# A change to a kernel

A Trainium2 kernel in Tile. Each change is traced through the code before it is run; then its result is given, and at the end why.

## The inputs

From the reference program:

~~~python
kernel_name = 'mk_adj_preln_d4_adj_256_99dc60'
~~~

The reference program's inputs, by name, type and shape:

~~~text
x: float32 [4096, 256]
adj: int32 [4096, 4096]
L0_gnn_positions: float32 [4096, 3]
L0_gnn_curv_feats: float32 [4096, 6]
L0_gnn_W: float32 [256, 256]
L0_gnn_a_l: float32 [8, 32]
L0_gnn_a_r: float32 [8, 32]
L0_gnn_Wc: float32 [8, 6]
L0_gnn_gate: float32 []
L1_gnn_W: float32 [256, 256]
L1_gnn_b_W: float32 [256]
L1_gnn_a_vec: float32 [512]
L1_gnn_b_a: float32 [1]
L2_gnn_W: float32 [256, 256]
L2_gnn_a: float32 [512, 1]
L2_gnn_wtrans: float32 [512, 256]
L3_gnn_W: float32 [4, 64, 256]
L3_gnn_b: float32 [4, 64]
~~~

## The kernel

This version passes the check below. Parts that the changes do not touch are left out, as marked.

~~~python
import math
from contextlib import ExitStack
import concourse.bass as bass
import concourse.tile as tile
from concourse import mybir
from concourse.masks import make_identity
from concourse._compat import with_exitstack
F32 = mybir.dt.float32
BF16 = mybir.dt.bfloat16
I32 = mybir.dt.int32
U32 = mybir.dt.uint32
FP16 = mybir.dt.float16
AF = mybir.ActivationFunctionType
OP = mybir.AluOpType
AX = mybir.AxisListType
PSUM = bass.MemoryType.PSUM
DRAM = bass.MemoryType.DRAM
P = 128
C = 256
# ... lines 20 to 23 left out
K3 = 4
# ... lines 25 to 56 left out
):
    nc = tc.nc
    N = x_in.shape[0]
    NT = N // P
    NG = N // R
    GP = P // R
    CH = min(N, 1024)
# ... lines 64 to 67 left out
    const = ctx.enter_context(tc.tile_pool(name="const", bufs=1))
    small = ctx.enter_context(tc.tile_pool(name="small", bufs=4))
    xpool = ctx.enter_context(tc.tile_pool(name="xpool", bufs=1))
    dram = ctx.enter_context(tc.tile_pool(name="scratch", bufs=1, space=DRAM))
    x = xpool.tile([P, NT, C], F32, name="x")
    step = min(NT, 8)
# ... lines 74 to 78 left out
    ident = const.tile([P, P], F32, name="ident")
# ... lines 80 to 95 left out
    def norm_transposed(hT, rows=None):
        with tc.tile_pool(name="ln", bufs=3) as ln, tc.tile_pool(
# ... lines 98 to 101 left out
                st = ln.tile([P, nc.vector.BN_STATS_DIM], F32, name="st")
# ... lines 103 to 124 left out
    def project(pool, v, hT, w_t, bias=None):
# ... lines 126 to 145 left out
    def attend(s, v, o_ps, ps_t, work, share=False):
# ... lines 147 to 172 left out
        tiles, steps, nmax, den = {}, {}, {}, {}
# ... lines 174 to 205 left out
    with tc.tile_pool(name="l0", bufs=1) as l0:
# ... lines 207 to 245 left out
        with tc.tile_pool(name="l0s", bufs=1) as l0s, tc.tile_pool(
            name="l0ps", bufs=1, space=PSUM
        ) as l0ps, tc.tile_pool(name="l0pv", bufs=2, space=PSUM) as l0pv:
# ... lines 249 to 255 left out
                ps = l0ps.tile([P, P], BF16, name="pt")
# ... lines 257 to 305 left out
        with tc.tile_pool(name="l0w", bufs=2) as l0w, tc.tile_pool(
            name="l0_s", bufs=2, space=PSUM
        ) as ps_s, tc.tile_pool(
            name="l0_t", bufs=2, space=PSUM
        ) as ps_t, tc.tile_pool(name="l0_o", bufs=1, space=PSUM) as ps_o:
# ... lines 311 to 334 left out
                    ps = ps_s.tile([P, CH], F32, name="ps")
# ... lines 336 to 379 left out
        ps = ps_pool.tile([P, NT], F32, name="pq")
# ... lines 381 to 396 left out
    with tc.tile_pool(name="l1", bufs=1) as l1:
# ... lines 398 to 400 left out
        with tc.tile_pool(name="l1s", bufs=1) as l1s, tc.tile_pool(
            name="l1ps", bufs=1, space=PSUM
        ) as l1ps, tc.tile_pool(name="l1pv", bufs=2, space=PSUM) as l1pv:
# ... lines 404 to 430 left out
        with tc.tile_pool(name="l1w", bufs=2) as l1w, tc.tile_pool(
            name="l1_t", bufs=3, space=PSUM
        ) as ps_t, tc.tile_pool(
            name="l1_o", bufs=2, space=PSUM
        ) as ps_o:
            def scores1(t):
                e = load_edges(l1w, t)
                s = l1w.tile([P, N], F32, name="s", bufs=3)
                def fill(c):
                    cols = slice(c * CH, (c + 1) * CH)
# ... lines 441 to 450 left out
    with tc.tile_pool(name="l2", bufs=1) as l2:
# ... lines 452 to 456 left out
        with tc.tile_pool(name="l2s", bufs=1) as l2s, tc.tile_pool(
            name="l2ps", bufs=1, space=PSUM
        ) as l2ps, tc.tile_pool(name="l2pv", bufs=2, space=PSUM) as l2pv:
# ... lines 460 to 469 left out
        with tc.tile_pool(name="l2w", bufs=2) as l2w, tc.tile_pool(
            name="l2_t", bufs=3, space=PSUM
        ) as ps_t, tc.tile_pool(
            name="l2_o", bufs=1, space=PSUM
        ) as ps_o:
            now = {}
            def scores2(i):
# ... lines 477 to 481 left out
                def fill(c):
                    cols = slice(c * CH, (c + 1) * CH)
# ... lines 484 to 520 left out
    with tc.tile_pool(name="l3", bufs=1) as l3:
        v = l3.tile([P, NT, C], F32, name="v3")
        vT = l3.tile([P, KC, N], F32, name="vT")
        with tc.tile_pool(name="l3s", bufs=1) as l3s, tc.tile_pool(
            name="l3pv", bufs=2, space=PSUM
        ) as l3pv:
# ... lines 527 to 531 left out
            for ko in range(KC):
                def to_vt(b, ps, ko=ko):
                    nc.scalar.activation(
                        vT[:, ko, b * 512 : (b + 1) * 512], ps, AF.Identity,
                        bias=b3p_s[:, ko : ko + 1], scale=1.0,
# ... lines 537 to 539 left out
        with tc.tile_pool(name="l3w", bufs=2) as l3w, tc.tile_pool(
            name="l3_s", bufs=2, space=PSUM
        ) as ps_s, tc.tile_pool(
            name="l3_t", bufs=2, space=PSUM
        ) as ps_t, tc.tile_pool(name="l3_o", bufs=2, space=PSUM) as ps_o:
            now = {}
            def scores3(i):
# ... lines 547 to 552 left out
                ko, at = divmod(k * D3, P)
                s = l3w.tile([P, N], F32, name="s", bufs=3)
                def fill(c):
                    cols = slice(c * CH, (c + 1) * CH)
                    ps = ps_s.tile([P, CH], F32, name="ps")
# ... lines 558 to 572 left out
            def products3(i, s, den):
                t, k = divmod(i, K3)
                cols = slice(k * D3, (k + 1) * D3)
# ... lines 576 to 582 left out
            pipelined(NT * K3, scores3, products3)
SEG = 16
KMAX = 24
PB = 2
RG = 4 * P
EC = 9
# ... lines 589 to 594 stand in the diff
FAR = 4096
FRACTION = 2.0**-13
OFF = -1.0e5
@with_exitstack
def gnn_lists(
    ctx: ExitStack,
# ... lines 601 to 624 left out
):
    nc = tc.nc
    N = x_in.shape[0]
    NT = N // P
    NB = NT
    HB = min(NB, 16)
    NH = NB // HB
    SB = P // SEG
    KP = HB * SB
# ... lines 634 to 639 stand in the diff
    dram = ctx.enter_context(tc.tile_pool(name="scratch", bufs=1, space=DRAM))
    nc.scalar.preload_act_table_set("natural_log_exp_and_others")
    def load(pool, src, name):
        t = pool.tile(list(src.shape), F32, name=name)
# ... lines 644 to 659 left out
    ident = const.tile([P, P], F32, name="ident")
    make_identity(nc, ident)
    number = const.tile([P, 1], I32, name="number")
    nc.gpsimd.iota(number, [[0, 1]], base=0, channel_multiplier=1)
    eps = const.tile([P, 1], F32, name="eps")
    nc.vector.memset(eps, EPS)
    ones = const.tile([P, P], F32, name="ones")
    nc.vector.memset(ones, 1.0)
    table0 = dram.tile([N, ROW0], F32, name="table0")
    table1 = dram.tile([N, ROW1], F32, name="table1")
    table2 = dram.tile([N, ROW1], F32, name="table2")
    table3 = dram.tile([N, ROW3], F32, name="table3")
    xs = [dram.tile([N, C], F32, name=f"x{i}") for i in (1, 2, 3)]
    rows_of = [dram.tile([P, EC * P], BF16, name=f"rows_of{t}") for t in range(NT)]
    ident_b = const.tile([P, P], BF16, name="ident_b")
# ... lines 675 to 682 stand in the diff
    inv = [const.tile([P, NT, n], F32, name=f"inv{i}") for i, n in enumerate((H0, 1, 2, K3))]
    bias1 = const.tile([P, C], F32, name="bias1")
    cst = const.tile([P, 1], F32, name="cst")
# ... lines 686 to 691 stand in the diff
        nc.scalar.activation(rstd, rstd, AF.Exp, scale=-0.5)
    def centred(work, xt, mv):
# ... lines 694 to 697 left out
        nc.vector.tensor_scalar(r, xt, mv[:, 0:1], 0.0, op0=OP.subtract, op1=OP.max)
# ... lines 699 to 705 left out
    def bank(pool, name, dtype=F32):
        t = pool.tile([P, 512], F32, name=name)
        return t if dtype == F32 else t.bitcast(dtype)
    def transposed(work, ps, h):
        pt = bank(ps, "pt")[:, :C].rearrange("p (k c) -> p k c", k=KC)
# ... lines 711 to 726 left out
    def split(first, second, third):
        nc.vector.tensor_sub(second, first, upper(first))
        nc.vector.tensor_sub(third, second, upper(second))
    def fetch(pool, src, shape, name, dtype=F32, bufs=3):
        a = pool.tile(shape, dtype, name=name, bufs=bufs)
        nc.sync.dma_start(a, src)
# ... lines 733 to 753 stand in the diff
        for i, (a, b) in enumerate(pairs):
            nc.tensor.matmul(o, lhsT=a, rhs=b, start=(i == 0), stop=(i == len(pairs) - 1))
    def heads(a, n):
        return a.rearrange("p k (h d) -> p k h d", h=n)
    def split_own(o, t, n):
        s = slice(t + 1 - n, t + 1)
        split(o[:, s, 0:1], o[:, s, 1:2], o[:, s, 2:3])
# ... lines 761 to 768 stand in the diff
    ) as ps_o:
        g = g_pool.tile([P, EC + 1, ROW0], F32, name="g").rearrange("p c k -> p (c k)")
        w0_s, w1_s, w2_s, b1_rep = (
            g[:, i * KC * C : i * KC * C + n].rearrange("p (k c) -> p k c", k=KC)
            for i, n in enumerate((KC * C, KC * C, KC * C, KC * P))
# ... lines 774 to 776 left out
        for i in range(2):
            enc.append(keep.tile([P, HB, KP], BF16, name=f"enc{i}"))
# ... lines 779 to 822 left out
        def through(dst, w_s, a_of):
            n = dst.shape[2]
            ps = bank(ps_t, "pt")[:, : KC * n].rearrange("p (k n) -> p k n", k=KC)
            for kc in range(KC):
                for ko in range(KC):
                    nc.tensor.matmul(
                        ps[:, kc, :], lhsT=w_s[:, ko, kc * P : (kc + 1) * P], rhs=a_of(ko),
# ... lines 830 to 832 left out
        seg_of = keep.tile([P, NH], F32, name="seg_of")
        edge = keep.tile([P, EC, KMAX + KX], FP16, name="edge")
        slot = keep.tile([P, KMAX + KX], F32, name="slot")
# ... lines 836 to 844 stand in the diff
        cv = keep.tile([P, NT, CF], F32, name="cv")
        bad = keep.tile([P, NT], F32, name="bad")
        keys = keep.tile([P, NT, KMAX], F32, name="keys")
        HALF = EC * P // 2
        def constants():
            nc.scalar.dma_start(cv, curv.rearrange("(t p) f -> p t f", p=P))
            nc.vector.tensor_copy(own0[:, :, 0, H0:], cv)
            for h in range(NH):
                nc.vector.tensor_scalar(
                    seg_of[:, h : h + 1], number, float(h * KP), float(1 << SEG), op0=OP.add, op1=OP.mult
                )
            nc.vector.memset(bad, 0.0)
        def constants_of_lists():
            diag_i = keep.tile([P, NT], I32, name="diag_i")
# ... lines 859 to 865 stand in the diff
                )
            edge_i = keep.tile([P, EC], I32, name="edge_i")
            nc.gpsimd.iota(edge_i, [[-P, EC]], base=HALF, channel_multiplier=-1)
            nc.vector.tensor_copy(edge, edge_i[:, :, None].to_broadcast([P, EC, KMAX + KX]))
# ... lines 870 to 876 stand in the diff
            nc.vector.tensor_copy(powers, powers.bitcast(F32))
            nc.gpsimd.affine_select(
                out=below, in_=ones, pattern=[[1, P]], compare_op=OP.is_gt, fill=0.0, base=0,
                channel_multiplier=-1,
            )
# ... lines 882 to 893 stand in the diff
            gate_s = load_row(keep, gate, EC * CF, "gate_s")
            nc.vector.tensor_scalar(wc_s, wc_s, gate_s, None, op0=OP.mult)
            nc.vector.tensor_copy(wc_b, wc_s[:, None, :].to_broadcast([EC * CF, EC, H0]))
            for base, step in ((0, 1), (CF - 1, -1)):
                nc.gpsimd.affine_select(
                    out=wc_b, in_=wc_b, pattern=[[-CF * step, EC], [0, H0]], compare_op=OP.is_ge,
                    fill=0.0, base=base, channel_multiplier=step,
# ... lines 901 to 951 left out
        def pack(r, k):
            m = masks.pop((r, k))
            for i in range(PB):
                b = k * PB + i
                h, at = divmod(b, HB)
# ... lines 957 to 986 left out
        of0 = [{} for _ in range(NT)]
        rstd0 = {}
        def norm0(t):
            q, i = divmod(t, 4)
            if i == 0:
                rstd0[q] = (
                    find.tile([P, 4, 2], F32, name="mv0"), find.tile([P, 4], F32, name="rstd0", bufs=3)
# ... lines 994 to 1012 left out
        def decode(key, cols, rest):
            t, n = key.shape[1:]
            def tmp(name, dtype=I32):
                return find.tile([P, t * n], dtype, name=f"{name}{n}", tag=f"{name}{n}", bufs=1)
# ... lines 1017 to 1035 left out
            nc.vector.scalar_tensor_tensor(
                rest, bits.rearrange("p (t k) -> p t k", k=n), 0.0,
                left.rearrange("p (t k) -> p t k", k=n), op0=OP.is_gt, op1=OP.mult,
            )
        lists = {}
        def fails(s, value, bound, op=OP.is_gt):
# ... lines 1042 to 1060 stand in the diff
            )
            nc.vector.tensor_scalar(
                more_i, more_i, SEG, 4, op0=OP.logical_shift_right, op1=OP.logical_shift_left
            )
            nc.vector.tensor_tensor(
                other, more_i[:, :, :, None].to_broadcast([P, n, 8, SEG]),
                col_no[:, None, None, :].to_broadcast([P, n, 8, SEG]), op=OP.add,
            )
            nc.vector.scalar_tensor_tensor(
                other, bit_i, 0.0, other, op0=OP.is_gt, op1=OP.mult
            )
# ... lines 1072 to 1121 stand in the diff
            st, both = of0[t]["st"], of0[t].pop("list")
            K = KMAX + KX
            pe = bank(ps_t, "pt")[:, : EC * K].rearrange("p (c k) -> p c k", c=EC)
            for c in range(EC):
                for i in range(2):
                    nc.tensor.matmul(
                        pe[:, c, :], lhsT=st[:, c * P : (c + 1) * P], rhs=both[:, i, :],
                        start=(i == 0), stop=False,
                    )
                nc.tensor.matmul(
# ... lines 1132 to 1149 stand in the diff
            b = of0[t]["b"] = bank(ps_b, "pb")
            pe = b[:, : (EC + 1) * V0].rearrange("p (c k) -> p c k", c=EC + 1)
            for c in range(EC + 1):
                for i in range(3):
                    lhs = ident_b if c == SELF else st[:, c * P : (c + 1) * P]
# ... lines 1155 to 1163 left out
            for a, b in ((0, 8), (8, EC)):
                pt = bank(ps_t, "pt", BF16)[:, : (b - a) * P].rearrange("p (c r) -> p c r", r=P)
# ... lines 1166 to 1186 left out
        def weigh0(t):
            g, e, b = of0[t]["g"], of0[t].pop("e"), of0[t].pop("b")
            K = EC + 1
# ... lines 1190 to 1213 left out
        def rows1(t):
# ... lines 1215 to 1217 left out
            nc.scalar.activation(row[:, 1:], pp[:, : C + 1], AF.Copy, scale=rstd)
            nc.scalar.activation(own[0][:, t, 0:1], pp[:, C + 1 :], AF.Identity, bias=cst, scale=rstd)
            store(tile_rows(table1, t), row)
            if t % 4 == 3:
                split_own(own[0], t, 4)
        plan = []
# ... lines 1224 to 1233 stand in the diff
        put(70, later_weights)
        for r in range(NR):
            for k in range(per_r):
                put(at_piece(r * per_r + k), piece, r, k)
                put(at_piece(r * per_r + k) + 2.5, pack, r, k)
        for t in range(NT):
            put(7 + t // 4 * 4 * T_ROWS, norm0, t)
            put(13 + t * T_ROWS, turn0, t)
            put(15.5 + t * T_ROWS, rows0, t)
        groups = [(q, GT) for q in range(0, NT, GT)]
        found = {}
        for q, n in groups:
            for t in range(q, q + n):
                last = at_piece((t // (RG // P) + 1) * per_r - 1) + 7 + 2.5 * (t % (RG // P))
                put(last, rank, t)
            put(last + 1, columns, q, n)
# ... lines 1250 to 1256 stand in the diff
            when = max(found[t] + 1.5 * (t % 4), begun[t] - AHEAD)
            put(when, mark, t)
            put(when + 4, find_edges, t)
# ... lines 1260 to 1265 stand in the diff
            put(w + 2, curve, t)
            put(w + 3, weigh0, t)
            put(w + 15, attend0, t)
# ... lines 1269 to 1279 stand in the diff
    ) as ps_s, tc.tile_pool(name="l_m", bufs=1, space=PSUM) as ps_m:
        total_s = kept.tile([P, C + K3], F32, name="total_s")
        def s_chunks(st):
            pt = ps_s.tile([P, EC + 7, P], BF16, name="s_ps")[:, :EC, :]
# ... lines 1284 to 1290 stand in the diff
                    of[t]["st"] = marked(work, t, 4)
                    store(rows_of[t], of[t]["st"])
                else:
# ... lines 1294 to 1309 stand in the diff
                pe = bank(ps_m, "pm")[:, : EC * 3]
                to_edges(pe.rearrange("p (c s) -> p c s", c=EC), st, upper(own_[:, t, :]))
                a = of["a"] = work.tile([P, EC + 1], F32, name="a")
                nc.vector.tensor_reduce(
                    a[:, :EC], pe.rearrange("p (c s) -> p c s", c=EC), AX.X, OP.add
                )
                nc.scalar.copy(a[:, SELF:], own_[:, t, 0:1])
# ... lines 1317 to 1323 left out
        with tc.tile_pool(name="l1_o", bufs=2, space=PSUM) as ps_o, tc.tile_pool(
            name="l1_t", bufs=2, space=PSUM
        ) as ps_t:
            def weigh1(t, of):
# ... lines 1328 to 1330 left out
                sw = of["sw"] = work.tile([P, EC + 1, P], F32, name="sw")
# ... lines 1332 to 1337 left out
            def attend1(t, of):
                sw, g = of.pop("sw"), of.pop("g")
# ... lines 1340 to 1352 left out
            def rows2(t, of):
                rstd = of.pop("rstd")
                row = rows12[t % len(rows12)]
                nc.scalar.activation(row[:, 1 : C + 1], of.pop("r"), AF.Copy, scale=rstd)
                pp = times(ps_t, of.pop("hT"), wcat2, 2)
                nc.vector.tensor_scalar(row[:, C + 1 :], pp[:, :1], rstd, None, op0=OP.mult)
                nc.vector.tensor_scalar(own[1][:, t, 0:1], pp[:, 1:], rstd, None, op0=OP.mult)
                store(tile_rows(table2, t), row)
# ... lines 1361 to 1367 stand in the diff
                ],
# ... lines 1369 to 1379 stand in the diff
        with tc.tile_pool(name="l2_o", bufs=1, space=PSUM) as ps_o, tc.tile_pool(
            name="l2_t", bufs=3, space=PSUM
        ) as ps_t:
            all_rows = kept.tile([P, C], F32, name="all_rows")
            nc.vector.memset(all_rows, 0.0)
            def weigh2(t, of):
                s = scores(of["g"], of.pop("a"))
# ... lines 1387 to 1417 stand in the diff
                scale = small.tile([P, 2], F32, name="scale")
                two = of["two"] = work.tile([P, 2, C], F32, name="two")
                for h, o in enumerate(of["o"]):
                    nc.vector.reciprocal(inv[2][:, t, h : h + 1], o[:, :1])
                nc.vector.tensor_scalar(scale, inv[2][:, t, :], sign, None, op0=OP.mult)
                for h, o in enumerate(of.pop("o")):
                    nc.scalar.activation(two[:, h, :], o[:, 1:], AF.Copy, scale=scale[:, h : h + 1])
            def turn_signed(t, of):
                two = of.pop("two")
                pt = bank(ps_t, "pt").rearrange("p (h k r) -> p h k r", h=2, k=KC)
# ... lines 1428 to 1454 left out
            def rows3(t, of):
# ... lines 1456 to 1460 left out
                store(tile_rows(table3, t), row)
                nc.vector.tensor_add(all_rows, all_rows, row)
                sq = work.tile([P, D3], F32, name="sq")
                for k in range(K3):
                    nc.scalar.activation(
# ... lines 1466 to 1472 stand in the diff
                ],
            )
            ps = bank(ps_m, "pm")[:, :C]
            nc.tensor.matmul(ps, lhsT=ones, rhs=all_rows, start=True, stop=True)
            nc.scalar.mul(total_s[:, :C], ps, math.e)
            nc.vector.memset(total_s[:, C:], N * math.e)
        with tc.tile_pool(name="l3_o", bufs=2, space=PSUM) as ps_o, tc.tile_pool(
            name="l3_v", bufs=3, space=PSUM
        ) as ps_v:
            def before3(t, of):
                st = of.pop("st")
                st_f = of["st_f"] = work.tile([P, EC * P], F32, name="st_f")
                nc.scalar.copy(st_f, st)
# ... lines 1486 to 1492 stand in the diff
                for a in range(0, EC, 2):
                    n = min(EC, a + 2) - a
                    pv = bank(ps_v, "pv").rearrange("p (k c) -> p k c", c=C)
                    for k in range(n):
                        nc.tensor.matmul(
                            pv[:, k, :], lhsT=st[:, (a + k) * P : (a + k + 1) * P],
# ... lines 1499 to 1509 left out
                w = bank(ps_m, "pm")[:, : K * K3].rearrange("p (k h) -> p k h", h=K3)
                nc.scalar.copy(w, s)
                nc.scalar.copy(g[:, :, C:], s)
                gh = heads(g[:, :, :C], K3)
                nc.vector.tensor_mul(gh, gh, w[:, :, :, None].to_broadcast([P, K, K3, D3]))
# ... lines 1515 to 1521 stand in the diff
                y = work.tile([P, K3, D3], F32, name="y")
                nc.vector.tensor_mul(
                    y, o[:, :C].rearrange("p (h d) -> p h d", h=K3),
                    inv[3][:, t, :, None].to_broadcast([P, K3, D3]),
                )
                nc.vector.scalar_tensor_tensor(
                    x, y.rearrange("p h d -> p (h d)"), 0.0, x, op0=OP.max, op1=OP.add
# ... lines 1529 to 1535 stand in the diff
            n_fit = kept.tile([P, len(inv)], F32, name="n_fit")
            for i, v in enumerate(inv):
                flat = v.rearrange("p t k -> p (t k)")
                nc.vector.tensor_scalar(fit[i], flat, LOW, None, op0=OP.is_gt)
                nc.vector.scalar_tensor_tensor(fit[i], flat, HIGH, fit[i], op0=OP.is_lt, op1=OP.mult)
                nc.vector.tensor_reduce(n_fit[:, i : i + 1], fit[i], AX.X, OP.add)
# ... lines 1542 to 1552 left out
def gnn_kernel(tc: tile.TileContext, a: dict, out: bass.AP):
    nc = tc.nc
    with tc.tile_pool(name="result", bufs=1, space=DRAM) as result:
# ... lines 1556 to 1625 left out
~~~

## The check

Each version is built for the chip and then run in the instruction-level simulator with its race detector on. The run must end, and the outputs must be finite and agree with the reference within bounds. A version can fail by a data race, a semaphore race, a deadlock, NaN or inf, wrong values, a read of memory that it has not written, or a refusal by the build. The simulator fills memory that was never written with NaN and refuses most reads of bytes that still belong to an earlier tile. Tile gives a tile its slot at its first write; tiles of one tag take their slots in the order in which the code first writes them, while other ready work may be reordered; a deadlock over slots is found when the kernel is built. The race detector takes semaphore waits and drains, with what follows from them, as order. Queue order serves between TensorE's matmuls and transposes, except in the row-tile case below; on another engine it does not order a compute instruction's write after an earlier compute instruction's read, whatever the distance. It also counts as data races, when nothing orders them, two engines on one PSUM bank and 32-partition quadrant, reads included; two matmuls from different row tiles of one tiling mode into one bank and quadrant; and two Pool instructions in which different Q7 cores both read or both write the same 16 partitions, the cores being counted from each operand's start partition. A wait on an engine's compute instruction covers its earlier compute instructions. Most reads of SBUF or PSUM bytes last written under another tensor's name are refused, padding included.

## Change 1, to the kernel above

~~~diff
--- before.py
+++ after.py
@@ -589,6 +589,8 @@
 HE = 5 * P
 SELF = EC
 KX = 8
+LATE = EC - 1
+EARLY = EC - 2
 G0, G1 = 5, 6
 ROW0, ROW1, ROW3 = C + H0 + CF, C + 2, C
 LOW, HIGH = 1.0e-34, 1.0e30
@@ -634,6 +636,7 @@
     NR = N // RG
     GT = min(NT, 4)
     MID = N // 2
+    NE = N - N // 8
     ctx.enter_context(tc.manual_schedule(engines={nc.tensor.engine}))
     const = ctx.enter_context(tc.tile_pool(name="const", bufs=1))
     small = ctx.enter_context(tc.tile_pool(name="small", bufs=4))
@@ -675,8 +678,8 @@
     sign = const.tile([P, 1], F32, name="sign")
     nbr = const.tile([P, NT, EC], U32, name="nbr")
     place = const.tile([P, EC * P], FP16, name="place")
-    minus = const.tile([P, NT], F32, name="minus")
-    degree = const.tile([P, NT], F32, name="degree")
+    minus = const.tile([P, NT, 2], F32, name="minus")
+    degree = const.tile([P, NT, 2], F32, name="degree")
     loop = const.tile([P, NT], F32, name="loop")
     own = [const.tile([P, NT, 3], F32, name=f"own{i}") for i in (1, 2)]
     self3 = const.tile([P, NT, K3], F32, name="self3")
@@ -686,6 +689,7 @@
     w3_s = const.tile([P, KC, C], F32, name="w3_s")
     wt_s = const.tile([P, 2 * KC, C], F32, name="wt_s")
     b3_s = const.tile([P, C], F32, name="b3_s")
+    g_pool = ctx.enter_context(tc.tile_pool(name="g", bufs=G0))
     rows12 = [const.tile([P, ROW1], F32, name=f"row12_{i}") for i in range(3)]
     def inverse(rstd, var):
         nc.scalar.activation(rstd, var, AF.Ln, bias=eps, scale=1.0)
@@ -733,21 +737,33 @@
         return a
     def marked(pool, t, bufs):
         off = pool.tile([P, EC * P], BF16, name="off", bufs=1)
-        nc.scalar.activation(off, place, AF.Abs, bias=minus[:, t : t + 1], scale=1.0)
+        nc.scalar.activation(off, place, AF.Abs, bias=minus[:, t, 0:1], scale=1.0)
         st = pool.tile([P, EC * P], BF16, name="st", bufs=bufs)
-        nc.vector.tensor_scalar(st, off, degree[:, t : t + 1], None, op0=OP.is_lt)
+        nc.vector.tensor_scalar(st, off, degree[:, t, 0:1], None, op0=OP.is_lt)
+        off = pool.tile([P, (EC - EARLY) * P], BF16, name="off_late", bufs=1)
+        nc.scalar.activation(off, place[:, EARLY * P :], AF.Abs, bias=minus[:, t, 1:2], scale=1.0)
+        late = st[:, EARLY * P :]
+        nc.vector.scalar_tensor_tensor(
+            late, off, degree[:, t, 1:2], late, op0=OP.is_lt, op1=OP.add
+        )
         return st
     def to_edges(pe, st, parts):
         for c in range(EC):
             nc.tensor.matmul(
                 pe[:, c, :], lhsT=st[:, c * P : (c + 1) * P], rhs=parts, start=True, stop=True
             )
-    def gather(t, g, table, width):
-        for c in range(EC):
+    def gather(t, g, table, width, chunks):
+        for c in chunks:
             nc.gpsimd.indirect_dma_start(
-                out=g[:, c, :width], out_offset=None, in_=table[:, :],
+                out=g[:, c, :width], out_offset=None, in_=table[: NE if c < EARLY else N, :],
                 in_offset=bass.IndirectOffsetOnAxis(ap=nbr[:, t, c : c + 1], axis=0),
             )
+    def gather_early(t, table, width, pool):
+        g = pool.tile([P, EC + 1, ROW0], F32, name="g")
+        gather(t, g, table, width, range(EARLY))
+        return g
+    def gather_late(t, g, table, width):
+        gather(t, g, table, width, range(EARLY, EC))
         nc.sync.dma_start(g[:, SELF, :width], tile_rows(table, t))
     def summed(o, s, g, width, first=()):
         pairs = list(first) + [(s[:, c, :], g[:, c, :width]) for c in range(EC)]
@@ -761,8 +777,8 @@
     with tc.tile_pool(name="keep", bufs=1) as keep, tc.tile_pool(
         name="find", bufs=2
     ) as find, tc.tile_pool(name="work0", bufs=2) as work, tc.tile_pool(
-        name="g0", bufs=G0
-    ) as g_pool, tc.tile_pool(name="a_k", bufs=2, space=PSUM) as ps_k, tc.tile_pool(
+        name="a_k", bufs=2, space=PSUM
+    ) as ps_k, tc.tile_pool(
         name="a_t", bufs=3, space=PSUM
     ) as ps_t, tc.tile_pool(name="a_b", bufs=2, space=PSUM) as ps_b, tc.tile_pool(
         name="a_o", bufs=1, space=PSUM
@@ -836,9 +852,18 @@
         col_no = keep.tile([P, SEG], I32, name="col_no")
         powers = keep.tile([P, SEG], I32, name="powers")
         below = keep.tile([P, P], F32, name="below")
+        up_to = keep.tile([P, P], F32, name="up_to")
+        second = keep.tile([P, 1], F32, name="second")
         room = keep.tile([P, 1], F32, name="room")
         from_ = keep.tile([P, 1], F32, name="from_")
         to = keep.tile([P, 1], F32, name="to")
+        floor = keep.tile([P, 1], F32, name="floor")
+        at = keep.tile([P, NT], F32, name="at")
+        at_late = keep.tile([P, NT], F32, name="at_late")
+        of_tile = keep.tile([P, NT, 2], F32, name="of_tile")
+        more = keep.tile([P, NT, 8], F32, name="more")
+        half_less = keep.tile([P, 1], F32, name="half_less")
+        last_col = keep.tile([P, EC], F32, name="last_col")
         noloop = keep.tile([P, NT], BF16, name="noloop")
         wc_b = keep.tile([EC * CF, EC, H0], F32, name="wc_b")
         own0 = keep.tile([P, NT, 3, H0 + CF], F32, name="own0")
@@ -859,7 +884,7 @@
             nc.scalar.dma_start(diag_i, diag)
             nc.vector.tensor_copy(ident_b, ident)
             place_i = keep.tile([P, P], I32, name="place_i")
-            nc.gpsimd.iota(place_i, [[2, P]], base=0, channel_multiplier=0)
+            nc.gpsimd.iota(place_i, [[2, P]], base=1 - 2 * HALF, channel_multiplier=0)
             for c in range(EC):
                 nc.gpsimd.tensor_scalar(
                     place[:, c * P : (c + 1) * P], place_i, float(2 * P * c), None, op0=OP.add
@@ -870,7 +895,10 @@
             slot_i = keep.tile([P, KMAX + KX], I32, name="slot_i")
             nc.gpsimd.iota(slot_i[:, :KMAX], [[1, KMAX]], base=-FAR, channel_multiplier=0)
             nc.gpsimd.iota(slot_i[:, KMAX:], [[1, KX]], base=-FAR, channel_multiplier=0)
-            nc.vector.tensor_copy(slot, slot_i)
+            nc.vector.tensor_scalar(slot, slot_i, 0.5, None, op0=OP.add)
+            nc.vector.memset(half_less, MID * FRACTION - 0.5)
+            nc.vector.memset(last_col[:, :EARLY], float(NE))
+            nc.vector.memset(last_col[:, EARLY:], float(N))
             nc.gpsimd.iota(col_no, [[1, SEG]], base=1, channel_multiplier=0)
             nc.vector.tensor_scalar(powers, col_no, 126.0, None, op0=OP.add)
             nc.vector.tensor_scalar(powers, powers, 23, None, op0=OP.logical_shift_left)
@@ -882,12 +910,21 @@
             nc.vector.tensor_scalar(
                 below[:, P // 2 :], below[:, P // 2 :], 1.0, None, op0=OP.subtract
             )
-            second = keep.tile([P, 1], F32, name="second")
+            nc.gpsimd.affine_select(
+                out=up_to, in_=ones, pattern=[[1, P]], compare_op=OP.is_ge, fill=0.0, base=0,
+                channel_multiplier=-1,
+            )
+            nc.vector.tensor_scalar(up_to, up_to, -1.0, None, op0=OP.mult)
             nc.vector.tensor_scalar(second, number, float(P // 2), None, op0=OP.is_ge)
             nc.vector.tensor_scalar(sign, second, -2.0, 1.0, op0=OP.mult, op1=OP.add)
-            nc.vector.tensor_scalar(room, second, float(EC * P), None, op0=OP.mult)
-            nc.vector.tensor_scalar(from_, second, float(EC * P - HE), None, op0=OP.mult)
+            nc.vector.tensor_scalar(room, second, float(HALF), float(-HALF), op0=OP.mult, op1=OP.add)
+            nc.vector.tensor_scalar(
+                from_, second, float(LATE * P - HE), float(-HALF), op0=OP.mult, op1=OP.add
+            )
             nc.vector.tensor_scalar(to, from_, float(HE), None, op0=OP.add)
+            nc.vector.tensor_scalar(
+                floor, second, float(-P), float(LATE * P - HALF), op0=OP.mult, op1=OP.add
+            )
             nc.vector.tensor_scalar(loop, diag_i, 0.0, None, op0=OP.is_gt)
             nc.vector.tensor_scalar(noloop, loop, 1.0, -OFF, op0=OP.subtract, op1=OP.mult)
             wc_s = load(keep, wc, "wc_s")
@@ -1042,19 +1079,17 @@
             nc.vector.scalar_tensor_tensor(bad[:, s], value, bound, bad[:, s], op0=op, op1=OP.add)
         def columns(q, n):
             s = slice(q, q + n)
-            fails(s, keys[:, s, KMAX - 1], 0.0)
             K = KMAX + KX
             def tmp(name, *shape):
                 return find.tile([P, GT, *shape], F32, name=name, bufs=1)[:, :n]
-            cols, rest, more = tmp("cols", K), tmp("rest", KMAX), tmp("more", 8)
+            cols, rest = tmp("cols", K), tmp("rest", KMAX)
             decode(keys[:, s, :], cols[:, :, :KMAX], rest)
             for i in range(n):
-                nc.vector.max(out=more[:, i, :], in_=rest[:, i, :])
-            fails(s, more[:, :, 7], 0.0)
+                nc.vector.max(out=more[:, q + i, :], in_=rest[:, i, :])
             more_i = find.tile([P, GT, 8], I32, name="more_i", bufs=1)[:, :n]
             bit_i = find.tile([P, GT, 8, SEG], I32, name="bit_i", bufs=1)[:, :n]
             other = tmp("other", 8, SEG)
-            nc.vector.tensor_copy(more_i, more)
+            nc.vector.tensor_copy(more_i, more[:, s, :])
             nc.vector.tensor_tensor(
                 bit_i, more_i[:, :, :, None].to_broadcast([P, n, 8, SEG]),
                 powers[:, None, None, :].to_broadcast([P, n, 8, SEG]), op=OP.bitwise_and,
@@ -1072,50 +1107,84 @@
             for i in range(n):
                 nc.vector.max(out=cols[:, i, KMAX:], in_=other[:, i].rearrange("p k s -> p (k s)"))
             fails(s, cols[:, :, K - 1], 0.0)
-            has = find.tile([P, GT, K], F32, name="has")[:, :n]
-            nc.vector.tensor_scalar(has, cols, 0.0, None, op0=OP.is_gt)
-            lasts = find.tile([P, GT], F32, name="lasts")[:, :n]
-            nc.vector.tensor_reduce(lasts, has[:, :, :KMAX], AX.X, OP.add)
-            nc.vector.tensor_reduce(degree[:, s], has, AX.X, OP.add)
+            is_ = find.tile([P, GT, 2, K], F32, name="is_")[:, :n]
+            for i, bound in enumerate((0.0, float(NE))):
+                nc.vector.tensor_scalar(is_[:, :, i, :], cols, bound, None, op0=OP.is_gt)
+            all_, lasts = tmp("all_", 2), find.tile([P, GT, 2], F32, name="lasts")[:, :n]
+            nc.vector.tensor_reduce(all_, is_, AX.X, OP.add)
+            nc.vector.tensor_reduce(lasts, is_[:, :, :, :KMAX], AX.X, OP.add)
+            nc.vector.tensor_sub(degree[:, s, 0], all_[:, :, 0], all_[:, :, 1])
+            nc.any.tensor_copy(degree[:, s, 1], all_[:, :, 1])
             both = find.tile([P, GT, 2, K], FP16, name="both")[:, :n]
             nc.vector.tensor_scalar(
                 both[:, :, 1, :], cols, float(-MID), FRACTION, op0=OP.add, op1=OP.mult
             )
-            lists[q] = (has, lasts, both)
+            lists[q] = (is_, lasts, both)
         def places(q, n):
             s = slice(q, q + n)
             K = KMAX + KX
-            has, lasts, both = lists.pop(q)
-            deg = degree[:, s]
-            ps = bank(ps_t, "pt")[:, : 2 * n].rearrange("p (a t) -> p a t", a=2)
-            nc.tensor.matmul(ps[:, 0, :], lhsT=below, rhs=deg, start=True, stop=True)
-            nc.tensor.matmul(ps[:, 1, :], lhsT=ones, rhs=deg, start=True, stop=True)
+            is_, lasts, both = lists.pop(q)
+            ps = bank(ps_t, "pt")[:, : 4 * n].rearrange("p (a t) -> p a t", a=4)
+            nc.tensor.matmul(ps[:, 0, :], lhsT=below, rhs=degree[:, s, 0], start=True, stop=True)
+            nc.tensor.matmul(ps[:, 1, :], lhsT=up_to, rhs=degree[:, s, 1], start=True, stop=True)
+            for i in range(2):
+                nc.tensor.matmul(ps[:, 2 + i, :], lhsT=ones, rhs=degree[:, s, i], start=True, stop=True)
             def tmp(name, *shape):
-                return find.tile([P, GT, *shape], F32, name=name)[:, :n]
-            at, end = tmp("at"), tmp("end")
-            nc.vector.tensor_scalar(at, ps[:, 0, :], room, None, op0=OP.add)
-            nc.vector.tensor_add(end, at, deg)
-            nc.vector.scalar_tensor_tensor(minus[:, s], at, -1.0, end, op0=OP.mult, op1=OP.subtract)
-            nc.vector.tensor_scalar(minus[:, s], minus[:, s], 1.0, None, op0=OP.add)
-            fails(s, ps[:, 1, :], float(EC * P))
-            fails(s, at, from_, OP.is_lt)
-            fails(s, end, to)
-            any_ = tmp("any_")
-            nc.vector.tensor_add(any_, deg, loop[:, s])
-            fails(s, any_, 0.5, OP.is_lt)
-            nc.vector.tensor_add(lasts, lasts, at)
-            place_ = tmp("place_", K)
-            for a, b, first in ((0, KMAX, at), (KMAX, K, lasts)):
+                return find.tile([P, GT, *shape], F32, name=name, bufs=1)[:, :n]
+            end, first, step = tmp("end"), tmp("first", 2), tmp("step", 2)
+            nc.vector.tensor_scalar(end, ps[:, 3, :], -1.0, float(HALF), op0=OP.mult, op1=OP.add)
+            nc.vector.tensor_scalar(
+                end, end, float(LATE * P - HALF), second, op0=OP.min, op1=OP.mult
+            )
+            nc.vector.scalar_tensor_tensor(
+                at[:, s], ps[:, 0, :], room, end, op0=OP.add, op1=OP.add
+            )
+            nc.vector.tensor_scalar(at_late[:, s], ps[:, 1, :], float(HALF), None, op0=OP.add)
+            nc.scalar.copy(of_tile[:, s, :], ps[:, 2:, :].rearrange("p a t -> p t a"))
+            for i, a in enumerate((at, at_late)):
+                nc.vector.scalar_tensor_tensor(
+                    minus[:, s, i], a[:, s], -2.0, degree[:, s, i], op0=OP.mult, op1=OP.subtract
+                )
+            nc.vector.tensor_sub(first[:, :, 0], at[:, s], lasts[:, :, 1])
+            nc.vector.tensor_sub(step[:, :, 0], at_late[:, s], first[:, :, 0])
+            nc.vector.tensor_sub(step[:, :, 1], lasts[:, :, 0], degree[:, s, 1])
+            nc.vector.tensor_add(first[:, :, 1], at[:, s], step[:, :, 1])
+            nc.vector.tensor_sub(step[:, :, 1], at_late[:, s], first[:, :, 1])
+            nc.vector.tensor_add(step[:, :, 1], step[:, :, 1], lasts[:, :, 1])
+            place_, late = tmp("place_", K), is_[:, :, 1, :]
+            for i, (a, b) in enumerate(((0, KMAX), (KMAX, K))):
+                shape = [P, n, b - a]
                 nc.vector.tensor_tensor(
-                    place_[:, :, a:b], first[:, :, None].to_broadcast([P, n, b - a]),
-                    slot[:, None, a:b].to_broadcast([P, n, b - a]), op=OP.add,
-                )
-            nc.vector.tensor_scalar(place_, place_, 0.5 - HALF, None, op0=OP.add)
+                    late[:, :, a:b], late[:, :, a:b], step[:, :, i : i + 1].to_broadcast(shape),
+                    op=OP.mult,
+                )
+                nc.vector.tensor_tensor(
+                    place_[:, :, a:b], first[:, :, i : i + 1].to_broadcast(shape),
+                    slot[:, None, a:b].to_broadcast(shape), op=OP.add,
+                )
+            nc.vector.tensor_add(place_, place_, late)
             nc.vector.scalar_tensor_tensor(
-                both[:, :, 0, :], has, float(FAR), place_, op0=OP.mult, op1=OP.add
+                both[:, :, 0, :], is_[:, :, 0, :], float(FAR), place_, op0=OP.mult, op1=OP.add
             )
             for i in range(n):
                 of0[q + i]["list"] = both[:, i]
+        def fits():
+            every = slice(0, NT)
+            def tmp(name):
+                return find.tile([P, NT], F32, name=name, bufs=1)
+            fails(every, keys[:, :, KMAX - 1], 0.0)
+            fails(every, more[:, :, 7], 0.0)
+            fails(every, at, from_, OP.is_lt)
+            fails(every, at_late, floor, OP.is_lt)
+            end, over, any_ = tmp("end_"), tmp("over"), tmp("any_")
+            nc.vector.tensor_add(end, at, degree[:, :, 0])
+            fails(every, end, to)
+            fails(every, of_tile[:, :, 0], float(LATE * P))
+            nc.vector.tensor_add(over, of_tile[:, :, 0], of_tile[:, :, 1])
+            fails(every, over, float(EC * P))
+            nc.vector.tensor_add(any_, degree[:, :, 0], degree[:, :, 1])
+            nc.vector.tensor_add(any_, any_, loop)
+            fails(every, any_, 0.5, OP.is_lt)
         def mark(t):
             of0[t]["st"] = marked(find, t, 7)
         def find_edges(t):
@@ -1132,18 +1201,18 @@
                     pe[:, c, :], lhsT=ident_b, rhs=edge[:, c, :], start=False, stop=True
                 )
             near = find.tile([P, EC, K], F32, name="near", bufs=1)
-            nc.scalar.copy(near, pe)
+            nc.scalar.activation(near, pe, AF.Abs, bias=half_less, scale=1.0)
+            to_col = find.tile([P, EC], F32, name="to_col")
+            nc.vector.tensor_reduce(to_col, near, AX.X, OP.min)
             nc.vector.scalar_tensor_tensor(
-                near, near, 0.5 + MID * FRACTION, near, op0=OP.is_le, op1=OP.mult
-            )
-            to_col = find.tile([P, EC], F32, name="to_col")
-            nc.vector.tensor_reduce(to_col, near, AX.X, OP.max)
-            nc.vector.tensor_scalar(to_col, to_col, -0.5, 1.0 / FRACTION, op0=OP.add, op1=OP.mult)
-            nc.vector.tensor_scalar(nbr[:, t, :], to_col, float(MID - 1), 0.0, op0=OP.add, op1=OP.max)
+                to_col, to_col, 1.0 / FRACTION, last_col, op0=OP.mult, op1=OP.min
+            )
+            nc.vector.tensor_scalar(nbr[:, t, :], to_col, -1.0, 0.0, op0=OP.add, op1=OP.max)
         def begin0(t):
             of0[t]["x"] = fetch(work, tile_rows(x_in, t), [P, C], "x", bufs=4)
-            g = of0[t]["g"] = g_pool.tile([P, EC + 1, ROW0], F32, name="g")
-            gather(t, g, table0, ROW0)
+            of0[t]["g"] = gather_early(t, table0, ROW0, g_pool)
+        def begin0_late(t):
+            gather_late(t, of0[t]["g"], table0, ROW0)
         V0 = H0 + CF
         def before0(t):
             st = of0[t].pop("st")
@@ -1224,10 +1293,10 @@
         def put(when, f, *a):
             plan.append((when, len(plan), f, a))
         per_r = NB // PB
-        T_PIECE, T_LATER, EARLY = 2.5, 2.5, 36
+        T_PIECE, T_LATER, FIRST = 2.5, 2.5, 36
         T_ROWS, T_TILE, AHEAD = 2.3, 11.5, 40
         def at_piece(i):
-            return 8 + T_PIECE * min(i, EARLY) + T_LATER * max(i - EARLY, 0)
+            return 8 + T_PIECE * min(i, FIRST) + T_LATER * max(i - FIRST, 0)
         put(0, constants)
         put(9, lambda: through(wcat0[:, :, C:], w0_s, lambda k: am[:, k, :]))
         put(20, constants_of_lists)
@@ -1250,7 +1319,7 @@
             put(last + 19, places, q, n)
             for t in range(q, q + n):
                 found[t] = last + 23
-        first = 17 + NT * T_ROWS
+        first = 17 + NE // P * T_ROWS
         begun = {}
         for t in range(NT):
             begun[t] = max(found[t] + 8, begun[t - 1] + T_TILE if t else first)
@@ -1260,6 +1329,7 @@
         for t in range(NT):
             w = begun[t] + 22
             put(begun[t], begin0, t)
+            put(max(begun[t] + 0.1, begun[0] + 12), begin0_late, t)
             put(w - 10, before0, t)
             put(w - 9, score0, t)
             put(w - 7.8, turn_d, t)
@@ -1269,11 +1339,12 @@
             put(w + 20, finish0, t)
             put(w + 24.6, turn1, t)
             put(w + 27, rows1, t)
+        put(found[NT - 1] + 20, fits)
         for _, _, f, a in sorted(plan, key=lambda p: p[:2]):
             f(*a)
         bad_1 = const.tile([P, 1], F32, name="bad_1")
         nc.vector.tensor_reduce(bad_1, bad, AX.X, OP.add)
-    with tc.tile_pool(name="g1", bufs=G1) as g_pool, tc.tile_pool(
+    with tc.tile_pool(name="g_more", bufs=G1 - G0) as g_more, tc.tile_pool(
         name="work", bufs=2
     ) as work, tc.tile_pool(name="kept", bufs=1) as kept, tc.tile_pool(
         name="l_s", bufs=1, space=PSUM
@@ -1284,7 +1355,7 @@
             for c in range(EC):
                 nc.tensor.transpose(pt[:, c, :], st[:, c * P : (c + 1) * P], ident_b)
             return pt
-        def run(table, width, room, x_of, steps, first=False):
+        def run(table, width, x_of, steps, first=False):
             of = [{} for _ in range(NT)]
             def loads(t):
                 if first:
@@ -1294,16 +1365,21 @@
                     of[t]["st"] = fetch(work, rows_of[t], [P, EC * P], "st", BF16, bufs=4)
                 of[t]["x"] = fetch(work, tile_rows(x_of, t), [P, C], "x", bufs=6)
             def begin(t):
-                g = of[t]["g"] = g_pool.tile([P, EC + 1, room], F32, name="g")
-                gather(t, g, table, width)
-            steps = [(-3, loads), (2 - G1, begin)] + [
+                of[t]["g"] = gather_early(t, table, width, g_more if t % G1 >= G0 else g_pool)
+            def begin_late(t):
+                gather_late(t, of[t]["g"], table, width)
+            def late_lag(t):
+                return -1 if t < 1 else -2 if t < 3 else -3
+            steps = [(-3, loads), (2 - G1, begin), (late_lag, begin_late)] + [
                 (lag, lambda t, f=f: f(t, of[t])) for lag, f in steps
             ]
-            lags = [lag for lag, _ in steps]
-            for r in range(min(lags), NT + max(lags)):
-                for lag, f in steps:
-                    if 0 <= r - lag < NT:
-                        f(r - lag)
+            rounds = {}
+            for lag, f in steps:
+                for t in range(NT):
+                    rounds.setdefault(t + (lag(t) if callable(lag) else lag), []).append((f, t))
+            for r in sorted(rounds):
+                for f, t in rounds[r]:
+                    f(t)
         def before12(own_):
             def before(t, of):
                 st = of.pop("st")
@@ -1361,7 +1437,7 @@
                 if t % 4 == 3:
                     split_own(own[1], t, 4)
             run(
-                table1, ROW1, ROW1, xs[0],
+                table1, ROW1, xs[0],
                 [
                     (0, weigh1), (2, finish1), (1, attend1), (2, turn2), (-1, before12(own[0])),
                     (2, rows2),
@@ -1369,11 +1445,13 @@
                 first=True,
             )
         HP = P // 2
+        HC = HE // P
+        S2 = LATE - HC
         def halves(a, step_c, step_h, inner):
             return [
                 bass.AP(
-                    tensor=a.tensor, offset=a.offset + h * (4 * step_c + step_h),
-                    ap=[a.ap[0], [step_c, 5]] + inner,
+                    tensor=a.tensor, offset=a.offset + h * (S2 * step_c + step_h),
+                    ap=[a.ap[0], [step_c, HC]] + inner,
                 )
                 for h in range(2)
             ]
@@ -1387,31 +1465,38 @@
                 w = work.tile([P, EC + 1, 2], F32, name="w2")
                 nc.scalar.activation(w[:, :, 0], s, AF.Exp)
                 nc.scalar.activation(w[:, :, 1], s, AF.Exp, scale=-1.0)
-                sw = of["sw"] = work.tile([P, 2, 6, 2, HP], F32, name="sw2")
+                sw = of["sw"] = work.tile([P, 2, HC + 2, 2, HP], F32, name="sw2")
+                st = of.pop("s")
                 for h, (s_h, w_h) in enumerate(
                     zip(
-                        halves(of.pop("s"), P, HP, [[0, 2], [1, HP]]),
+                        halves(st, P, HP, [[0, 2], [1, HP]]),
                         halves(w, 2, 0, [[1, 2], [0, HP]]),
                     )
                 ):
-                    nc.vector.tensor_mul(sw[:, h, :5], s_h, w_h)
+                    nc.vector.tensor_mul(sw[:, h, :HC], s_h, w_h)
+                both_signs = [P, 2, 2, HP]
+                nc.vector.tensor_mul(
+                    sw[:, :, HC],
+                    st[:, LATE, :].rearrange("p (h r) -> p h r", h=2)[:, :, None, :].to_broadcast(both_signs),
+                    w[:, LATE, :][:, None, :, None].to_broadcast(both_signs),
+                )
                 w_s = small.tile([P, 2], F32, name="w_s")
                 nc.vector.tensor_scalar(w_s, w[:, SELF, :], loop[:, t : t + 1], None, op0=OP.mult)
                 nc.vector.tensor_mul(
-                    sw[:, :, 5],
-                    ident.rearrange("p (h r) -> p h r", h=2)[:, :, None, :].to_broadcast([P, 2, 2, HP]),
-                    w_s[:, None, :, None].to_broadcast([P, 2, 2, HP]),
+                    sw[:, :, HC + 1],
+                    ident.rearrange("p (h r) -> p h r", h=2)[:, :, None, :].to_broadcast(both_signs),
+                    w_s[:, None, :, None].to_broadcast(both_signs),
                 )
             def attend2(t, of):
                 sw, g = of.pop("sw"), of.pop("g")
                 of["o"] = []
                 for h in range(2):
                     o = bank(ps_o, f"o{h}")[:, : C + 1]
-                    for i in range(6):
-                        c = SELF if i == 5 else 4 * h + i
+                    for i in range(HC + 2):
+                        c = (S2 * h + i, LATE, SELF)[max(i - HC + 1, 0)]
                         nc.tensor.matmul(
                             o, lhsT=sw[:, h, i].rearrange("p s r -> p (s r)"), rhs=g[:, c, : C + 1],
-                            start=(i == 0), stop=(i == 5),
+                            start=(i == 0), stop=(i == HC + 1),
                         )
                     of["o"].append(o)
             def signed2(t, of):
@@ -1466,7 +1551,7 @@
                         sq, row[:, k * D3 : (k + 1) * D3], AF.Square, accum_out=self3[:, t, k : k + 1]
                     )
             run(
-                table2, ROW1, ROW1, xs[1],
+                table2, ROW1, xs[1],
                 [
                     (0, weigh2), (1, signed2), (2, finish2), (0, attend2), (2, turn3), (1, turn_signed),
                     (2, rows3), (-1, before12(own[1])), (1, through_wt),
@@ -1486,7 +1571,7 @@
                 s = of["s"] = work.tile([P, EC, P], F32, name="s_f")
                 nc.scalar.copy(s, s_chunks(st))
             def weigh3(t, of):
-                g, st = of["g"], of.pop("st_f")
+                g, st = of["g"][:, :, : C + K3], of.pop("st_f")
                 K = EC + 1
                 v = work.tile([P, EC, C], F32, name="v", bufs=1)
                 s = work.tile([P, K, K3], F32, name="s3")
@@ -1515,7 +1600,7 @@
             def attend3(t, of):
                 g = of.pop("g")
                 o = of["o"] = bank(ps_o, "o")[:, : C + K3]
-                summed(o, of.pop("s"), g, C + K3, [(ident, total_s), (ident, g[:, SELF, :])])
+                summed(o, of.pop("s"), g, C + K3, [(ident, total_s), (ident, g[:, SELF, : C + K3])])
             def finish3(t, of):
                 o, x = of.pop("o"), of.pop("x")
                 nc.vector.reciprocal(inv[3][:, t, :], o[:, C:])
@@ -1529,7 +1614,7 @@
                 )
                 store(tile_rows(out, t), x)
             run(
-                table3, ROW3, C + K3, xs[2],
+                table3, ROW3, xs[2],
                 [(0, weigh3), (1, attend3), (-1, before3), (2, finish3)],
             )
             fit = [kept.tile([P, NT * v.shape[2]], F32, name=f"fit{i}") for i, v in enumerate(inv)]
~~~

### Trace

1. Diff in order.
- Constants LATE=8, EARLY=7, NE=N-N/8. `minus` and `degree` gain a last axis of 2.
- `g_pool` moves to the outer stack (5 slots of [P,10,ROW0]).
- `marked` adds tag `off_late` and a second pass on `st[:, 896:]`.
- Gathers split into chunks 0..6 over `table[:NE]` and chunks 7,8 over the whole table.
- `keep` gains `up_to`, `second`, `floor`, `at`, `at_late`, `of_tile`, `more`, `half_less`, `last_col`. The `place`, `slot`, `room` and `from_` offsets change.
- `columns`, `places` and `find_edges` are rewritten, and `fits` is new.
- The plan adds `begin0_late` and `fits`. `g_more` has 1 slot, and `run` gets a per-tile late lag.
- `weigh2` and `attend2` use HC=5, S2=3 and `sw2` with 7 blocks. Layer 3 slices g to C+K3.

2. Names. `EARLY` was a local of the scheduling code. It is now `FIRST` in both the assignment and `at_piece`, so the module constant stays visible to `gather`. `more` is no longer assigned in `columns`, and `at` is assigned locally only in `pack`, so both closures reach the `keep` tiles. `second` is created earlier and written before `sign`, `room`, `from_` and `floor` read it. No unbound name shows.

3. `marked`. `place` = 2x+1-1152 for position x, magnitude at most 1151, exact in FP16. `minus` = -2a-d. |2(x-576)+1-2a-d| < d holds exactly for the d positions from a. Near the threshold the values are at most about 32, exact in BF16. With d=0 nothing is marked. `late` adds the second interval onto `st`, already written by the `is_lt`; the in-place operand has the same pattern. Sound.

4. Are position formulas consistent? `up_to` is -1 for m>=k, so `at_late` = 576 - inclusive late sum. Late edges fill downward from 576. For rows 64 and up, `end` = min(576-total_late, 448), and `below` gives minus the suffix sum, so early edges end where late ones start or at chunk 8's start. Rows below 64 start at -576 and go up. Example: 448 early edges per half and 128 late give first half [-576,-128), second half [0,448), late [448,576). Disjoint. `fits` checks early total<=1024, sum<=1152 and `at_late`>=`floor` (448 for the first half, 320 for the second). 320 is chunk 7's start, matching EARLY=7.

5. List indices. Keys come from `max`, largest first, so late columns lead if decoding keeps that order; `decode` is left out. With l0 entries and l1 late in the first list: late k goes to first0+step0+k = at_late+k, early k to at-l1+k. In the second list early starts at at+l0-deg1, and index m1=deg1-l1 gives at+l0-l1, right after the first list's. Late gives at_late+l1+k. Both follow. The `slot` offset carries 0.5 and -FAR, and `is_[0]` restores FAR. `is_[1]` is overwritten only after `all_` and `lasts` were reduced from it. FP16 holds 575.5 exactly.

6. `find_edges`. A match gives 0.5+(col-MID)/8192. Adding MID/8192-0.5 leaves col/8192, at most 0.5 if N=4096. A neighbour entry one above gives at least 1, and one below gives |col'/8192-1|>=0.5. `min` selects the match. Unused positions give |edge-0.25| at least 0.25, clipped by `last_col`; their `st` column is zero. Index = min(...,NE)-1 <= NE-1 for chunks 0..6 and <= N-1 for 7 and 8; lower end 0. In bounds, and `last_col` is filled in both slices.

7. Can an early gather read a row not yet stored? Code order decides what Tile sees. For NT=32: NE/P=28, `first`=17+64.4=81.4; row tile 27 is stored at 15.5+62.1=77.6, before. Late gathers are at no less than 93.4; tile 31's store is at 86.8, before. For NT=16: first=49.2, tile 13 at 45.4; late 61.2, tile 15 at 50. The key encoding (segment times 65536 in fp32) points to N no larger than 4096. `before0` of tile 0 ties with its late gather at begun+12, but the late one was put first, and `score0` is at +13. Closed by `max(begun[t] + 0.1, begun[0] + 12)`.

8. `run` rounds. begin(t) at t-4. Late: t=0 at -1, t=1 at -1, t=2 at 0, t=3 at 0, t=4 at 1, t=31 at 28. weigh(t) is at t, and steps are appended in list order, so at round 0 all of tile 0's g is written before reading. Later tables are stored in a previous `run`, before any gather of them in code. Nothing reads a missing late chunk.

9. Slots. t%6==5 goes to `g_more`; each other t reuses the buffer of t-6, as five of every six use `g_pool`. The last reader of t-6 is at round t-5 at latest (attend lag 1), and begin(t) is at t-4. Across layers with NT=32: the last pool tiles are 26,27,28,30,31, and tiles 0..4 take them; tile 5 takes 29's. All those readers precede in code. No slot cycle.

10. Widths. In layers 1 and 2 g is ROW0 wide with ROW1 filled. `attend2` reads C+1; `weigh3` slices to C+K3 and fills C: by a copy; `attend3` slices SELF. `scores` and `attend1` are left out, so an open-ended slice there cannot be excluded. SELF is loaded by the late half.

11. `places`. Four fp32 matmuls into disjoint columns of one bank, each start and stop, so cleared bits cost nothing. Vector and Scalar read that bank; the tile dependency orders same-bank pairs. Each Vector instruction has one PSUM input, as the Trainium skill's PSUM page requires. Buffers of 1 for `end`, `first`, `step`, `place_` are local to the call. `is_` and `lasts` keep 2 as `has` did.

12. `fits` at found+20 follows all `places` (found-4) and precedes the `bad` reduce. `at`, `at_late`, `of_tile`, `more` have all NT columns written by then.

13. `weigh2`. Chunks 0..4 or 3..7 through `halves`, then chunk 8, then SELF. Positions: first half up to 64 (chunk 4's end), second half from -192 (chunk 3) to 448, matching `from_`/`to`; second-half late in chunk 7 is within 3..7. Product shapes are [P,2,2,64] on all three operands, with only `st` in PSUM. `attend2` c for i=0..6: 0..4,8,9 for h=0 and 3..7,8,9 for h=1. Complete.

14. Space. `sw2` gains 2 KiB over two buffers, g gains 6*40 bytes per extra column; the total cannot be formed from printed lines.

15. Forecast: pass. The riskiest access is the early gather from a partly written table, closed by `last_col` at NE and the store order of step 7. Remaining doubt is hidden g slices and SBUF space.

Verdict before the run: it passes the check (chance of passing: 78 in 100).

### Result

The version passed the check.

## Why change 1 passed

A near version read memory that it had not written, or went out of bounds:

~~~text
RuntimeError: Attempt to read data for sbuf tensor g_1495 (id: 380) accessed memory that's partially uninitialized
~~~

From that version to this one:

~~~diff
--- before.py
+++ after.py
@@ -1330,5 +1330,5 @@
             w = begun[t] + 22
             put(begun[t], begin0, t)
-            put(max(begun[t] + 0.1, begun[0] + 13.2 + 0.1 * t), begin0_late, t)
+            put(max(begun[t] + 0.1, begun[0] + 12), begin0_late, t)
             put(w - 10, before0, t)
             put(w - 9, score0, t)
~~~

The split gather leaves part of `g` unwritten until `begin0_late` runs. `gather_early` fills chunks 0 to 6. Chunks 7, 8 and `SELF` come only from `gather_late`. By the code, functions are called in plan order (`sorted(plan, key=lambda p: p[:2])`), so a reader called first has no write to depend on.

The tight case is tile 0. With `w = begun[t] + 22`, `before0` is planned at begun[0]+12 and `score0` at +13. The passing line `put(max(begun[t] + 0.1, begun[0] + 12), begin0_late, t)` puts the late half at +12, ahead of `score0`. It comes before `before0` too if the two sums are equal, since it is put first.

The near version placed tile 0's late half at begun[0]+13.2, after both. Its message, a read of `g_1495` that is "partially uninitialized", fits exactly that. The reader is likely `score0` of tile 0; its body is left out and the message does not name it. Tile 1 was safe there: its late half came at no later than begun[1]+1.8.

The other limit also holds. Late gathers read the whole table. With NT=32 they start at 93.4 or later, while the last `rows0` is at 86.8. The early gathers read `table[:NE]`, whose last row tile is stored at 77.6, before 81.4.

On a chip. No chip run of this version is shown, and a pass in the simulator leaves that open.

The trace in hindsight. The forecast was right. Step 7 decided it: it set the late gather against both the last row store and tile 0's first readers, naming `score0` at +13. Three steps have a false statement. Step 1: `keep` does not gain `second`; it was a `keep` tile before, and only its creation moved. Step 9: the last pool tiles 26, 27, 28, 30 and 31 hold for the later boundaries only; layer 0 puts every tile in `g_pool`, so with NT=32 layer 1 takes the buffers of 27 to 31 and its tile 5 a fresh `g_more` slot, with the layer 0 readers still earlier in the code. Step 8: "Later tables are stored in a previous `run`"; `table1` is stored by `rows1` in the layer 0 plan, still ahead of the first `run`. The result settles the doubts of steps 10 and 14: no hidden slice of `g` read unwritten bytes, and the space sufficed. Step 5's key order and step 13's "only `st` in PSUM" rested on left-out lines. The tie in step 7 assumed that `w - 10` and `begun[0] + 12` round alike, which was not checked.

To carry over. When one load is split into an early and a late part planned by numeric times, compare the late part's time for the first tile with that tile's first reader, and with the last store to the table it reads.
